# A change to a kernel

A Trainium2 kernel in raw Bass. Each change is traced through the code before it is run; then its result is given, and at the end why.

## The kernel

This version passes the check below. Parts that the changes do not touch are left out, as marked.

~~~python
from contextlib import ExitStack
import numpy as np
import concourse.bass as bass
from concourse import mybir
P = 128
F32, F16, BF16, I32 = mybir.dt.float32, mybir.dt.float16, mybir.dt.bfloat16, mybir.dt.int32
ALU = mybir.AluOpType
ACT = mybir.ActivationFunctionType
AX = mybir.AxisListType.X
SX, SW = 16.0, 1024.0
SH = 256.0
SN, SE, SHE = 8.0, 256.0, 64.0
# ... lines 13 to 20 left out
def linker(eng, sem, base=0):
    n = [0]
    def link(ins, reg=None, met=None):
        n[0] += 1
        ins.then_inc(sem, 1)
        if reg is None:
            eng.wait_ge(sem, base + n[0])
        else:
            hold(eng, reg, sem, base + n[0], met)
    link.n = n
    return link
def build(nc, x, xT, itokA, itokC, Wi0, Wi1, Wo, sWi0, sWi1, sWo, g0, g1T, gamma0, beta0, routerT, guT, dnT,
          cW1, cb1T, cW2, cb2, cgammaT, cbetaT, w1T, b1T, w2T, b2, out):
    NB, S, D = x.shape
    TOK = NB * S
    NT = TOK // P
    TB = S // P
    KD = D // P
    NEA, _, F = Wi0.shape
    FC = F // P
    PAIRS = FC // 2
    NP = 2 * PAIRS
    E, _, F2 = guT.shape
    FE = F2 // 2
    KE = FE // P
    NL, _, A = cW1.shape
    TOPK = 2
    NBLK = (TOPK * TOK + E * (P - 1)) // P
    UNR = 3
# ... lines 50 to 56 left out
    PHASES = [(0, 9, 4), (9, 17, 6), (17, NBLK, NB)]
# ... lines 58 to 64 left out
    with ExitStack() as ctx:
# ... lines 66 to 69 left out
        def sem(name):
            return ctx.enter_context(nc.semaphore(name))
# ... lines 72 to 78 left out
        hid_hl = sb("hid_hl", [P, 2, 2, 2, S], F16)
# ... lines 80 to 99 left out
        itC = sb("itC", [1, NB], I32)
# ... lines 101 to 129 left out
        tab = book[:, 0:4 * NBLK]
        tab_i = tab.bitcast(I32)
        o = 4 * NBLK
        be_i, src_i = (book[0:1, o + n * NBLK:o + (n + 1) * NBLK].bitcast(I32) for n in range(2))
# ... lines 134 to 159 left out
        halves = [pb(f"psum_half{i}", [P, 4, 512]) for i in range(2)]
        pG = [halves[0][:, i, :] for i in range(2)]
        pL = [halves[0][:, 2 + i, :] for i in range(2)]
        pD = halves[1][:, 0:2, :]
        pM, pR = halves[1][:, 2, :], halves[1][:, 3, :]
# ... lines 165 to 177 left out
        up_done, dn_done = sem("up_done"), sem("dn_done")
# ... lines 179 to 248 left out
        def load_entry(sp, i, u):
# ... lines 250 to 253 left out
            sp.dma_start(tab[:, bass.ds(j * 4, 4)], place_dram[bass.ds(row, P), :]).then_inc(tab_in[u], 16)
# ... lines 255 to 265 left out
        def cond_sp(sp):
            sp.dma_start(itA[0:1, :], itokA.rearrange("(a n) -> a n", a=1)).then_inc(ids_in, 16)
            sp.dma_start(itC[0:1, :], itokC.rearrange("(a n) -> a n", a=1)).then_inc(ids_in, 16)
# ... lines 269 to 384 left out
        def norm_root(pool, g, lk):
# ... lines 386 to 389 left out
            nc.gpsimd.tensor_tensor(nmr, zero2, vpe, ALU.subtract).then_inc(rstd_done, 1)
# ... lines 391 to 398 left out
        def place_rows(pool, n):
            pool.wait_ge(pads_stored, 16)
            pool.wait_ge(placed, n + 1)
            nc.gpsimd.tensor_tensor(vals_i[:, :, 2:4], vals_i[:, :, 2:4],
                                    batch_rows[:, 0:1].unsqueeze(2).to_broadcast([P, GA, 2]), ALU.add).then_inc(pool_route, 1)
# ... lines 404 to 408 left out
        def cond_pool(pool, held, gather):
# ... lines 410 to 415 left out
            link(nc.gpsimd.affine_select(out=ident[:, :], in_=ident[:, :], compare_op=ALU.not_equal, fill=1.0,
                                         base=0, pattern=[[-1, P]], channel_multiplier=1))
            upper = xnT[:, 0, 0:P]
            link(nc.gpsimd.affine_select(out=upper, in_=ones[:, :], compare_op=ALU.is_gt, fill=0.0,
                                         base=0, pattern=[[1, P]], channel_multiplier=-1))
# ... lines 421 to 444 left out
            def iteration(i):
# ... lines 446 to 456 left out
                if i == NB - 1:
                    pool.wait_ge(xn_stored, 16 * PHASES[0][2])
                    pool.wait_ge(up_done, (NB - 1) * NP + PAIRS)
# ... lines 460 to 465 left out
        def move_out(act, dst, count):
            act.wait_ge(dn_done, count)
            nc.scalar.activation(dst[:, :, :], pD[:, :, 0:D], ACT.Copy, scale=1.0 / (SH * SW)).then_inc(ev_done, 1)
# ... lines 469 to 479 left out
        def cond_act(act):
            def early(n):
                src, hi, lo, scale = early_piece(n)
                act.wait_ge(early_arrived[n], 32 if EARLY[n][0] == "x" else 16)
                nc.scalar.activation(hi, src, ACT.Copy, scale=scale).then_inc(early_hi, 1)
            def iteration(i):
                first = isinstance(i, int) and i == 0
                for p in range(NP):
# ... lines 488 to 504 left out
                    for u in pieces_of(i)[p]:
                        src, hi, lo, scale, arrived, loads = conv_piece(u, i)
                        act.wait_ge(arrived, loads * 16)
                        if u == 2 and not first:
                            act.wait_ge(up_done, i * NP)
                        if u == 4 and not first:
                            act.wait_ge(dn_done, i * NP)
                        if u == 6 and first:
                            act.wait_ge(early_lo, 10)
                        nc.scalar.activation(hi, src, ACT.Copy, scale=scale).then_inc(conv_hi, 1)
                    act.wait_ge(h_done, n + 1)
                    if not (first and p < 2):
                        act.wait_ge(dn_done, n - 1)
                    nc.scalar.activation(hid_hl[:, q, 0], hid[:, :, :], ACT.Copy).then_inc(hh_done, 1)
# ... lines 519 to 531 left out
        def gate_dve(dve, held, slot, g, lk):
# ... lines 533 to 542 left out
            if slot == 2:
# ... lines 544 to 548 left out
                nc.vector.tensor_scalar(dl2, logit2, mx1, None, ALU.subtract).then_inc(dlt_done, 1)
# ... lines 550 to 565 left out
        def logits_dve(dve, g, lk):
# ... lines 567 to 572 left out
            v.tensor_tensor(lg, lg, m2.unsqueeze(2).to_broadcast([P, TB, E]), ALU.subtract).then_inc(shift_done, 1)
# ... lines 574 to 621 left out
        def table_dve(dve, step, phase, lk):
# ... lines 623 to 625 left out
            late = int(phase > 0)
            cmp, sel = (at[late][:, 0:n * E].rearrange("p (j e) -> p j e", e=E) for at in (cmp_at, sel_at))
            before = sel_at[late][:, 0:(E + 1) * E].rearrange("p (a e) -> p a e", e=E)
            by_j = iota_j[0:1, 0:n].unsqueeze(2).to_broadcast([1, n, E])
            def over_j(ap):
                return ap.unsqueeze(1).to_broadcast([1, n, E])
# ... lines 632 to 635 left out
            if step == "counts":
# ... lines 637 to 640 left out
                if phase:
                    lk(v.tensor_tensor(free_e, nbf_e, used[:, 0:E], ALU.subtract))
                    free = free_e
                lk(v.tensor_tensor(before, ecap[0:1, :].unsqueeze(2).to_broadcast([1, E + 1, E]),
                                   ecap[0:1, 0:E].unsqueeze(1).to_broadcast([1, E + 1, E]), ALU.is_gt))
                lk(v.tensor_tensor(before, before, free.unsqueeze(1).to_broadcast([1, E + 1, E]), ALU.mult))
                lk(v.tensor_reduce(from_e, before, AX, ALU.add))
                if phase:
                    lk(v.tensor_tensor(val_e, used, from_e, ALU.subtract))
# ... lines 650 to 659 left out
            if step == "blocks":
                exp_f = lg_row[:, 0:n]
                lk(v.tensor_tensor(cmp, over_j(from_e[:, 1:E + 1]), by_j, ALU.is_le))
                lk(v.tensor_tensor(step_e, val_e[:, 1:E + 1], val_e[:, 0:E], ALU.subtract))
                lk(v.tensor_tensor(sel, cmp, over_j(step_e), ALU.mult))
                lk(v.tensor_reduce(exp_f, cmp, AX, ALU.add))
                lk(v.tensor_scalar(be_i[:, first:end], exp_f, float(E - 1), None, ALU.min))
# ... lines 667 to 669 left out
        def cond_dve(dve, held, first_split):
            def early(n):
                src, hi, lo, scale = early_piece(n)
                dve.wait_ge(early_hi, n + 1)
                nc.vector.scalar_tensor_tensor(lo, src, scale, hi, ALU.mult, ALU.subtract).then_inc(early_lo, 1)
            for n in range(PRO):
                early(n)
            def iteration(i):
                first = isinstance(i, int) and i == 0
                second = isinstance(i, int) and i == 1
                last = isinstance(i, int) and i == NB - 1
                lk = linker(dve, dve_link, (i - 1) * DVE_LINKS)
                for p in range(NP):
                    n = i * NP + p
# ... lines 684 to 687 left out
                    nc.vector.scalar_tensor_tensor(hid[:, :, :], pL[q][:, :].rearrange("p (c s) -> p c s", c=2),
# ... lines 689 to 692 left out
                    def split():
                        dve.wait_ge(hh_done, n + 1)
                        nc.vector.tensor_tensor(hid_hl[:, q, 1], hid[:, :, :], hid_hl[:, q, 0],
                                                ALU.subtract).then_inc(hl_done, 1)
                    soon = p == PAIRS + 1 or (last and p == NP - 1)
# ... lines 698 to 701 left out
                    for u in pieces_of(i)[p]:
                        src, hi, lo, scale, arrived, loads = conv_piece(u, i)
                        dve.wait_ge(conv_hi, converted(i, u))
                        nc.vector.scalar_tensor_tensor(flat3(lo), src, scale, flat3(hi),
                                                       ALU.mult, ALU.subtract).then_inc(conv_lo, 1)
# ... lines 707 to 716 left out
                    if last and p == NP - 1:
# ... lines 718 to 732 left out
        def gate_pe(pe, held, step, g):
            if step == "columns":
# ... lines 735 to 739 left out
                for c in range(2 * KD):
                    src = (E_out if c < KD else S_out)[0:1, 0, (c % KD) * P:(c % KD + 1) * P]
                    last = nc.tensor.transpose(pR[:, c:c + 1], src, ident[0:1, 0:1])
                last.then_inc(gt_done, 1)
            if step == "hidden":
                pe.wait_ge(gprod_done, g + 1)
                nc.tensor.matmul(pR[:, 0:D], ones[:, :], gprod, start=True, stop=True).then_inc(hg_done, 1)
            if step == "transpose":
                pe.wait_ge(xn_ready, g + 1)
                for t in range(TB):
                    for k in range(KD):
                        last = nc.tensor.transpose(pM[:, k * S + t * P:k * S + (t + 1) * P],
                                                   XN[:, t, k * P:(k + 1) * P], ident[:, :])
                last.then_inc(xnt_done, 1)
            if step == "logits":
                pe.wait_ge(xnTc_done, g + 1)
                for t in range(TB):
                    for k in range(KD):
                        last = nc.tensor.matmul(pM[:, t * E:(t + 1) * E], xnT[:, k, t * P:(t + 1) * P],
# ... lines 759 to 781 left out
        def cond_pe(pe, held, first_rows):
            def up(i, p):
                q, s = p % 2, p // PAIRS
                n = i * NP + p
                if not (isinstance(i, int) and i == 0 and p < 2):
# ... lines 787 to 791 left out
                tok = bass.ds(i * S, S)
                for c in range(2):
                    f = slice((2 * (p % PAIRS) + c) * P, (2 * (p % PAIRS) + c + 1) * P)
                    for bank, j in ((pG[q], 0), (pL[q], 2)):
                        o = bank[:, c * S:(c + 1) * S]
                        wh, wl = ffn_w(s, j), ffn_w(s, j + 1)
                        for k in range(KD):
                            nc.tensor.matmul(o, wh[:, k, f], XTh[:, k, tok], start=(k == 0), stop=False)
                            nc.tensor.matmul(o, wh[:, k, f], XTl[:, k, tok], start=False, stop=False)
                            last = nc.tensor.matmul(o, wl[:, k, f], XTh[:, k, tok], start=False,
                                                    stop=(k == KD - 1))
                last.then_inc(up_done, 1)
            def down(i, p):
                q, s = p % 2, p // PAIRS
                n = i * NP + p
                pe.wait_ge(hl_done, n + 1)
                if p == 0 and not (isinstance(i, int) and i == 0):
                    pe.wait_ge(ev_done, i * 2)
                if p == PAIRS:
                    pe.wait_ge(ev_done, i * 2 + 1)
                    pe.wait_ge(conv_lo, converted(i, 4))
                if p == PAIRS + 2:
                    pe.wait_ge(conv_lo, converted(i, 5))
                woh, wol = ffn_w(s, 4), ffn_w(s, 5)
                for t in range(TB):
                    ts = slice(t * P, (t + 1) * P)
                    for c in range(2):
                        f = 2 * (p % PAIRS) + c
                        hh, hl = hid_hl[:, q, 0, c, ts], hid_hl[:, q, 1, c, ts]
                        nc.tensor.matmul(pD[:, t, 0:D], hh, woh[:, f, :],
                                         start=(p % PAIRS == 0 and c == 0), stop=False)
                        nc.tensor.matmul(pD[:, t, 0:D], hh, wol[:, f, :], start=False, stop=False)
                        last = nc.tensor.matmul(pD[:, t, 0:D], hl, woh[:, f, :], start=False,
                                                stop=(p % PAIRS == PAIRS - 1 and c == 1))
                last.then_inc(dn_done, 1)
            def iteration(i):
                first = isinstance(i, int) and i == 0
                second = isinstance(i, int) and i == 1
                for p in range(NP):
# ... lines 831 to 833 left out
                    if p >= LAG:
                        if first and p - LAG in (0, 2):
                            pe.wait_ge(early_lo, 8 + (p - LAG) // 2)
                        down(i, p - LAG)
                    elif not first:
                        down(i - 1, NP - LAG + p)
# ... lines 840 to 850 left out
            keep_warm(pe, pM, 14)
            pe.wait_ge(early_lo, 1)
            keep_warm(pe, pM, 6)
# ... lines 854 to 859 left out
            down(NB - 1, NP - 2)
            first_rows()
            down(NB - 1, NP - 1)
        mix = ffn_area[:, 0:12 * nw // 2].bitcast(F32)
        xg = [mix[:, u * D:(u + 1) * D] for u in range(UNR)]
        orow = [mix[:, (UNR + u) * D:(UNR + u + 1) * D] for u in range(UNR)]
# ... lines 866 to 873 stand in the diff
                             "hth_done", "htl_done", "dnb_done", "out_ready"))
        mix_link = sem("mix_link")
        NI = NBLK // UNR
        adapt = ffn_area[:, :].bitcast(F32)
        base = 2 * UNR * D + KD * P
        per = KD * A + D + 2 * KD
        aRows = adapt[:, base:base + NB * per].rearrange("p (b v) -> p b v", b=NB)
        aW1 = aRows[:, :, 0:KD * A].rearrange("p b (k a) -> p b k a", k=KD)
        aW2 = aRows[0:A + 1, :, KD * A:KD * A + D]
        aGam = aRows[:, :, KD * A + D:KD * A + D + KD]
        aBet = aRows[:, :, KD * A + D + KD:per]
        base += NB * per
        aB1 = adapt[0:A, base:base + NB]
# ... lines 887 to 892 stand in the diff
        aH = adapt[0:A + 1, base:base + S]
        assert base + S <= 12 * nw // 2, (base + S, 12 * nw // 2)
        X = stage[:, :, :].rearrange("p a b -> p (a b)").rearrange("p (n d) -> p n d", n=NT)
        w1_in = xt_area[:, 0:2 * KD * F].bitcast(F32).rearrange("p (k f) -> p k f", k=KD)
# ... lines 897 to 902 stand in the diff
        one_row = sem("one_row")
        rank_rows = moe_dram[0:TOPK * TOK, :].rearrange("(r b t p) d -> p b r t d", r=TOPK, t=TB, p=P)
        OWN = 2
        rank_in = [[sem(f"rank_in{b}_{r}") for r in range(TOPK)] for b in range(OWN)]
# ... lines 907 to 912 left out
        wq_link, wt_ready, wt_done, wd_ready, wd_done, w_scaled = (sem(n) for n in (
            "wq_link", "wt_ready", "wt_done", "wd_ready", "wd_done", "w_scaled"))
# ... lines 915 to 922 left out
        pW = pM
# ... lines 924 to 926 left out
        def top_of(dve, link, bank, n, top, diag, t_done, d_ready):
            dve.wait_ge(t_done, 1)
            link(nc.vector.tensor_reduce(top, bank[0:n, 0:P], AX, ALU.max))
            nc.vector.tensor_scalar(diag, ident[0:n, 0:n], top, None, ALU.mult).then_inc(d_ready, 1)
        def step_of(dve, link, bank, n, full, step, inv, d_done):
            dve.wait_ge(d_done, 1)
            link(nc.vector.tensor_copy(full, bank[:, P:P + n]))
            link(nc.vector.tensor_scalar(step, full, 1e-6, 1.0 / 127.0, ALU.max, ALU.mult))
            link(nc.vector.reciprocal(inv, step))
        def turn_max(pe, part, bank, n, t_ready, t_done):
            pe.wait_ge(t_ready, 1)
            nc.tensor.transpose(bank[0:n, 0:P], part, ident[:, :]).then_inc(t_done, 1)
        def spread_max(pe, diag, bank, n, d_ready, d_done):
            pe.wait_ge(d_ready, 1)
            nc.tensor.matmul(bank[:, P:P + n], ones[0:n, :], diag, start=True, stop=True).then_inc(d_done, 1)
        SHOWN = -(-PHASES[1][1] // UNR) * UNR
        def moe_pool(pool):
            held = pool.alloc_register("held_pool")
            def gather_shown(j):
# ... lines 946 to 951 left out
                nc.gpsimd.indirect_dma_start(xg[j % UNR], None, xn_dram[0:known, :], bass.IndirectOffsetOnAxis(
                    ap=tab_i[:, 4 * j + 3:4 * j + 4], axis=0)).then_inc(xg_in[j % UNR], 16)
            def scatter_shown(j):
                pool.wait_ge(out_ready, j + 1)
                nc.gpsimd.indirect_dma_start(moe_dram, bass.IndirectOffsetOnAxis(
                    ap=tab_i[:, 4 * j + 2:4 * j + 3], axis=0), orow[j % UNR], None).then_inc(moe_stored[j % UNR], 16)
            def gather(i, u, links):
# ... lines 959 to 961 left out
                nc.gpsimd.tensor_copy(tok_col[:, u:u + 1], tab_i[:, bass.ds(j * 4 + 3, 1)]).then_inc(mix_link, 1)
                hold(pool, held, mix_link, links, (consts, 10))
                nc.gpsimd.indirect_dma_start(xg[u], None, xn_dram, bass.IndirectOffsetOnAxis(
                    ap=tok_col[:, u:u + 1], axis=0)).then_inc(xg_in[u], 16)
            def scatter(i, u, links):
                j = i * UNR + u
                pool.wait_ge(moe_stored[u], i * 16)
                nc.gpsimd.tensor_copy(dest_col[:, u:u + 1], tab_i[:, bass.ds(j * 4 + 2, 1)]).then_inc(mix_link, 1)
                pool.wait_ge(mix_link, links)
                hold(pool, held, out_ready, j + 1, (consts, 10))
                nc.gpsimd.indirect_dma_start(moe_dram, bass.IndirectOffsetOnAxis(
                    ap=dest_col[:, u:u + 1], axis=0), orow[u], None).then_inc(moe_stored[u], 16)
# ... lines 974 to 977 left out
            for j in range(SHOWN):
                if j + UNR + 1 < SHOWN + UNR:
# ... lines 980 to 996 left out
                if j == 10:
                    place_rows(pool, 3)
                    scatter_places(range(0, 4))
                if j == 11:
# ... lines 1001 to 1014 stand in the diff
            def split_x(j):
                act.wait_ge(xt_done, j + 1)
                nc.scalar.activation(xgT[:, 0], pX[:, 0:D].rearrange("p (k s) -> p k s", k=KD), ACT.Copy,
                                     scale=SN).then_inc(xh_done, 1)
            def emit(j):
                act.wait_ge(dnb_done, j + 1)
                if j >= UNR:
# ... lines 1022 to 1028 stand in the diff
                if not last:
                    split_x(j + 1)
                if isinstance(j, int) and 0 < j < SHOWN:
                    emit(j - 1)
                if isinstance(j, int) and j == 2:
# ... lines 1034 to 1055 stand in the diff
            for n, part in enumerate(w2q):
                nc.scalar.activation(part, w2_in[:, n * 4:(n + 1) * 4, :], ACT.Copy, bias=-MAGIC)
        def moe_sp(sp):
            store_xn = cond_sp(sp)
# ... lines 1060 to 1062 left out
            for k in range(KD):
                sp.dma_start(w1_in[:, k, :], w1T.rearrange("(k p) f -> p k f", p=P)[:, k]).then_inc(ffn1_in, 16)
            for c in range(0, FC, FC // 2):
                sp.dma_start(w2_in[:, c:c + FC // 2], w2T.rearrange("(c p) d -> p c d", p=P)[:, c:c + FC // 2]
# ... lines 1067 to 1088 stand in the diff
                sp.wait_ge(moe_stored[u], NI * 16)
            for b in range(RB):
                load_rows(sp, b)
        def moe_dve(dve):
            def split_x(j):
                dve.wait_ge(xh_done, j + 1)
                nc.vector.scalar_tensor_tensor(xgT[:, 1], pX[:, 0:D].rearrange("p (k s) -> p k s", k=KD), SN,
                                               xgT[:, 0], ALU.mult, ALU.subtract).then_inc(xl_done, 1)
            def emit(i, u):
                dve.wait_ge(dnb_done, i * UNR + u + 1)
                if not (isinstance(i, int) and i == 0):
                    dve.wait_ge(moe_stored[u], i * 16)
                nc.vector.tensor_scalar(orow[u], pD[:, 0, 0:D], 1.0 / (SHE * SE), None,
# ... lines 1102 to 1120 stand in the diff
            route_dve(dve, "probs", 2, rl)
            route_dve(dve, "first", 2, rl)
            gl = linker(dve, dve_link, (NB - 1) * DVE_LINKS)
            def finish_rows():
                dve.wait_ge(rstd_done, NB)
                dve.wait_ge(res_done, NB)
                for t in range(TB):
                    rl(nc.vector.tensor_scalar(XN[:, t, :], XN[:, t, :], mv[:, t, 0:1], rstd[:, t:t + 1],
                                               ALU.subtract, ALU.mult))
                gb = gam[:, :].unsqueeze(1).to_broadcast([P, TB, D])
                bb = bet[:, :].unsqueeze(1).to_broadcast([P, TB, D])
# ... lines 1132 to 1137 left out
            def between(j):
# ... lines 1139 to 1166 left out
                    table_dve(dve, "read", 2, tl)
                if j == 11:
                    table_dve(dve, "counts", 2, tl)
                if j == 12:
# ... lines 1171 to 1177 stand in the diff
            halves_of_w = [w1_in[:, k, :] for k in range(KD)] + [
                w2_in[:, c:c + FC // 2, :].rearrange("p c d -> p (c d)") for c in range(0, FC, FC // 2)]
            def weight_max(n):
                lk(nc.vector.tensor_reduce(wpart[:, n:n + 1], halves_of_w[n], AX, ALU.max, apply_absolute_value=True))
            for u in range(UNR):
                block(NI - 3, u)
# ... lines 1184 to 1186 left out
            block(NI - 2, 0)
            weight_max(3)
            block(NI - 2, 1)
            nc.vector.tensor_reduce(wmax, wpart.rearrange("p (w h) -> p w h", h=2), AX, ALU.max).then_inc(wt_ready, 1)
            block(NI - 2, 2)
            top_of(dve, lk, pW, 2, wtop, wdiag, wt_done, wd_ready)
            block(NI - 1, 0)
            step_of(dve, lk, pW, 2, wall, wstep, winv, wd_done)
            for j, w in enumerate((w1_in, w2_in)):
                nc.vector.tensor_scalar(w, w, winv[:, j:j + 1], MAGIC, ALU.mult, ALU.add).then_inc(w_scaled, 1)
                block(NI - 1, j + 1, last=(j == 1))
            emit(NI - 1, UNR - 1)
# ... lines 1199 to 1201 left out
        def moe_pe(pe):
            def transpose_x(i, u):
                pe.wait_ge(xg_in[u], i * 16 + 16)
                if not (isinstance(i, int) and i * UNR + u == 0):
                    pe.wait_ge(xl_done, i * UNR + u)
                for k in range(KD):
                    last = nc.tensor.transpose(pX[:, k * P:(k + 1) * P], xg[u][:, k * P:(k + 1) * P], ident[:, :])
                last.then_inc(xt_done, 1)
            def gate_up(i, u):
                j = i * UNR + u
# ... lines 1212 to 1219 stand in the diff
                        nc.tensor.matmul(bank[:, :], xgT[:, 0, k, :], wh, start=(k == 0), stop=False)
                        nc.tensor.matmul(bank[:, :], xgT[:, 1, k, :], wh, start=False, stop=False)
                        last = nc.tensor.matmul(bank[:, :], xgT[:, 0, k, :], wl, start=False, stop=(k == KD - 1))
                    last.then_inc(gu_done, 1)
            def transpose_h(j):
                pe.wait_ge(hm_done, j + 1)
                if not (isinstance(j, int) and j == 0):
                    pe.wait_ge(htl_done, j)
                for k in range(KE):
                    last = nc.tensor.transpose(pH[:, k * P:(k + 1) * P], hm[:, k * P:(k + 1) * P], ident[:, :])
                last.then_inc(ht_done, 1)
# ... lines 1231 to 1258 stand in the diff
                pe.wait_ge(gelu_done, NB * NP)
                transpose_x(0, 0)
            cond_pe(pe, held, first_rows)
            pe.wait_ge(table_ready, 1)
            pe.reg_load(expert[0], be_i[0:1, 0:1])
            pe.wait_ge(h_done, NB * NP)
            pe.wait_ge(conv_lo, NB * NCONV)
            for j in range(SHOWN):
                if j + 1 in (PHASES[1][0], PHASES[2][0]):
                    pe.wait_ge(table_ready, 2 if j + 1 == PHASES[1][0] else 3)
# ... lines 1269 to 1275 stand in the diff
                block(NI - 2, u)
            turn_max(pe, wmax, pW, 2, wt_ready, wt_done)
            block(NI - 1, 0)
            spread_max(pe, wdiag, pW, 2, wd_ready, wd_done)
            for u in range(1, UNR):
                block(NI - 1, u, last=(u == UNR - 1))
            down(NI - 1, UNR - 1)
            keep_warm(pe, pR, 38)
# ... lines 1284 to 1296 left out
        pT2, pA, pT3 = pR, pG[1], [pG[0], pL[0]]
# ... lines 1298 to 1315 left out
        def adapt_act(act):
            for step in range(-1, NB + 3):
                b = step
                if 0 <= b < NB:
# ... lines 1320 to 1322 left out
                    nc.scalar.activation(aH[0:A, :], pA[0:A, 0:S], ACT.Relu, bias=aB1[:, b:b + 1]).then_inc(relu_done, 1)
                b = step + 1
                if b < NB:
# ... lines 1326 to 1328 left out
                    nc.scalar.activation(x2T, pT2.rearrange("p (k s) -> p k s", k=KD), ACT.Copy).then_inc(t2c_done, 1)
# ... lines 1330 to 1337 left out
                if 0 <= b < NB:
                    act.wait_ge(t3_done, b + 1)
                    for k in range(KD):
                        last = nc.scalar.activation(x3T[:, k, b * S:(b + 1) * S], pT3[b % 2][:, k * S:(k + 1) * S],
                                                    ACT.Identity, bias=aBet[:, b, k:k + 1], scale=aGam[:, b, k:k + 1])
# ... lines 1343 to 1345 left out
        def adapt_dve(dve):
            v = nc.vector
            st = stats[:, :].rearrange("p (n s) -> p n s", s=6)
            for step in range(-1, NB + 4):
# ... lines 1350 to 1374 left out
                if 0 <= b < NB:
# ... lines 1376 to 1381 left out
                    else:
                        for n in range(b * TB, (b + 1) * TB):
                            v.tensor_scalar(X3[:, n, :], X3[:, n, :], mvv[:, n, 0:1], rstd_all[:, n:n + 1],
                                            ALU.subtract, ALU.mult).then_inc(nrm2_dve, 1)
# ... lines 1386 to 1396 left out
        def adapt_pe(pe):
            pe.wait_ge(one_row, 1)
            for step in range(-1, NB + 3):
                b = step
                if b == 0:
                    keep_warm(pe, pL[1], 2)
                if 0 <= b < NB:
# ... lines 1404 to 1406 left out
                    for k in range(KD):
                        last = nc.tensor.matmul(pA[0:A, 0:S], aW1[:, b, k, :], x2T[:, k, :],
# ... lines 1409 to 1421 left out
                if 0 <= b < NB:
                    if b >= NB - 3:
                        keep_warm(pe, pL[1], 2)
# ... lines 1425 to 1435 left out
                if step == NB + 2:
                    keep_warm(pe, pL[1], 4)
                b = step
                if 0 <= b < NB:
# ... lines 1440 to 1442 left out
                    for t in range(TB):
                        last = nc.tensor.matmul(pD[:, t, 0:D], aH[:, t * P:(t + 1) * P], aW2[:, b, :],
# ... lines 1445 to 1448 left out
        HT = TOK // 2
# ... lines 1450 to 1469 left out
        acc = [halves[t // 8][:, (t % 8) // 2, (t % 2) * D:(t % 2 + 1) * D] for t in range(NT)]
        def gelu_ready(f, hi):
            return sum(b - a for g, a, b in GELU[:[n for n, p in enumerate(GELU) if p[0] == f and p[2] == hi][0] + 1])
# ... lines 1473 to 1481 left out
        def bias_parts(pool):
# ... lines 1483 to 1485 left out
            for n in range(3):
                lk(nc.gpsimd.tensor_copy(b2_parts[n], left))
                if n < 2:
                    lk(nc.gpsimd.tensor_tensor(b2_left, left, b2_parts[n], ALU.subtract))
                    left = b2_left
            nc.gpsimd.memset(b2_left[:, 0:1], 0.0).then_inc(b2_done, 1)
        def ffn1_pool(pool):
            for n, b in enumerate(BY_POOL):
# ... lines 1494 to 1496 left out
        def ffn1_act(act):
            nc.scalar.activation(tiny[:, 52:53], iota_p[:, :], ACT.Gelu)
            act.wait_ge(r1_done, 1)
            nc.scalar.activation(x3q[:, :, 0:CH], x3T[:, :, 0:CH], ACT.Copy, bias=-MAGIC).then_inc(q1_act, 1)
            act.wait_ge(s1_done, 1)
            for n, (f, a, b) in enumerate(GELU):
                if n == 1:
                    act.wait_ge(r1_done, 3)
                    nc.scalar.activation(x3q[:, :, 2 * CH:3 * CH], x3T[:, :, 2 * CH:3 * CH], ACT.Copy,
                                         bias=-MAGIC).then_inc(q1_act, 1)
                act.wait_ge(mm1_done, MM1.index((f, (b - 1) // 2)) + 1)
                nc.scalar.activation(h_all[:, f, a * CH:b * CH],
                                     halves[f % 2][:, a:b, :].rearrange("p b n -> p (b n)"),
                                     ACT.Gelu, bias=b1s[:, f:f + 1], scale=s1).then_inc(g_done, b - a)
            for u in ON_ACT:
# ... lines 1512 to 1515 left out
                for b in SCALED_AT.get(u, ()):
                    act.wait_ge(s2_done, 1)
                    act.wait_ge(acc_done, b + 1)
                    bank = halves[b // 4][:, b % 4, :].rearrange("p (t d) -> p t d", t=TB)
                    nc.scalar.activation(X3[:, b * TB:(b + 1) * TB, :], bank, ACT.Copy, scale=s2).then_inc(sc_done, 1)
# ... lines 1521 to 1524 left out
        def ffn1_dve(dve):
# ... lines 1526 to 1534 left out
            def back_x(c):
                dve.wait_ge(r1_done, c + 1)
                v.tensor_scalar(x3q[:, :, c * CH:(c + 1) * CH], x3T[:, :, c * CH:(c + 1) * CH], MAGIC, None,
                                ALU.subtract).then_inc(q1_dve, 1)
# ... lines 1539 to 1554 left out
            def grid_h(u):
                f, c = UNITS[u]
                part = h_all[:, f, c * HT:(c + 1) * HT]
                v.tensor_scalar(part, part, hinv, MAGIC, ALU.mult, ALU.add).then_inc(rh_done, 1)
            def back_h(u):
                f, c = UNITS[u]
                dve.wait_ge(rh_done, u + 1)
                v.tensor_scalar(hq[:, f, c * HT:(c + 1) * HT], h_all[:, f, c * HT:(c + 1) * HT], MAGIC, None,
                                ALU.subtract).then_inc(qh_dve, 1)
# ... lines 1564 to 1570 left out
            for b in BY_DVE:
                dve.wait_ge(acc_done, b + 1)
                bank = halves[b // 4][:, b % 4, :].rearrange("p (t d) -> p t d", t=TB)
                v.scalar_tensor_tensor(X3[:, b * TB:(b + 1) * TB, :], bank, s2, X[:, b * TB:(b + 1) * TB, :],
                                       ALU.mult, ALU.add).then_inc(o_done, 1)
        def max_everywhere(pe, part, bank, rdy, dn):
            pe.wait_ge(rdy, 1)
            nc.tensor.matmul(bank[:, 0:P], part.to_broadcast([P, P]), ident[:, :], start=True, stop=True).then_inc(dn, 1)
# ... lines 1579 to 1686 left out
~~~

## The check

Each version is built for the chip and then run in the instruction-level simulator with its race detector on. The run must end, and the outputs must be finite and agree with the reference within bounds. A version can fail by a data race, a semaphore race, a deadlock, NaN or inf, wrong values, a read of memory that it has not written, or a refusal by the build. The simulator fills memory that was never written with NaN and refuses most reads of bytes that still belong to an earlier tile.

## Change 1, to the kernel above

~~~diff
--- before.py
+++ after.py
@@ -866,8 +866,20 @@
         sg = gelu_g[:, :, :].rearrange("p c s -> p (c s)")
         hm = hid[:, :, :].rearrange("p c s -> p (c s)")
         xgT = mix[:, 2 * UNR * D:2 * UNR * D + KD * P].bitcast(F16).rearrange("p (h k s) -> p h k s", h=2, k=KD)
-        hT = hid_hl[:, 0].rearrange("p h c s -> p h (c s)").rearrange("p h (k s) -> p h k s", k=KE)
+        hT_near = hid_hl[:, 0].rearrange("p h c s -> p h (c s)").rearrange("p h (k s) -> p h k s", k=KE)
         pX, pH = pG[1], pL[1]
+        TURNED = range(NBLK - UNR * 5, NBLK - 2)
+        up_banks = [pL[0], halves[1][:, 1, :], pR]
+        turned_in = [sem(f"turned_in{u}") for u in range(UNR)]
+        X_LOOP = TURNED.start // UNR
+        def is_turned(j):
+            return not isinstance(j, int) or j in TURNED
+        def up_bank(j, u):
+            return up_banks[u] if is_turned(j) else pL[0]
+        def out_of(j):
+            if not isinstance(j, int) or j - 2 in TURNED:
+                return 2 if not isinstance(j, int) or j - 1 in TURNED else 2
+            return None if j - 1 in TURNED else 1
         xg_in, moe_stored = [sem(f"xg_in{u}") for u in range(UNR)], [sem(f"moe_stored{u}") for u in range(UNR)]
         xt_done, xh_done, xl_done, gu_done, silu_done, hm_done, ht_done, hth_done, htl_done, dnb_done, out_ready = (
             sem(n) for n in ("xt_done", "xh_done", "xl_done", "gu_done", "silu_done", "hm_done", "ht_done",
@@ -887,6 +899,7 @@
         base += NB
         RB = 4
         rr = adapt[:, base:base + RB * TOPK * TB * D].rearrange("p (q r t d) -> p q r t d", q=RB, r=TOPK, t=TB)
+        h_at = [adapt[:, base + n * KE * P:base + (n + 1) * KE * P].bitcast(F16) for n in range(2 * UNR)]
         base += RB * TOPK * TB * D
         x2T = adapt[:, base:base + KD * S].rearrange("p (k s) -> p k s", k=KD)
         base += KD * S
@@ -897,6 +910,10 @@
         w2_in = xt_area[:, 2 * KD * F:].bitcast(F32).rearrange("p (c d) -> p c d", c=FC)
         b1_sb = tiny[:, 44:44 + FC]
         b2_sb = gam[:, :]
+        h_split = [h_at[u].rearrange("p (h f) -> p h f", h=2) for u in range(UNR)]
+        h_turned = [h_at[UNR + u].rearrange("p (h k s) -> p h k s", h=2, k=KE) for u in range(UNR)]
+        def hT_of(j, u):
+            return h_turned[u] if is_turned(j) else hT_near
         adapt_in, ffn1_in = sem("adapt_in"), sem("ffn1_in")
         FFN1_LOADS = 16 * (KD + 2 + 2 + NB)
         rows_in = [sem(f"rows_in{q}") for q in range(RB)]
@@ -1001,14 +1018,14 @@
                     scatter_places(range(4, GA))
                 if j:
                     scatter_shown(j - 1)
-            scatter_shown(SHOWN - 1)
             I0 = SHOWN // UNR
             with pool.Fori(I0, NI - 1) as i:
                 for u in range(UNR):
                     gather(i + 1, u, (i - I0) * 2 * UNR + 2 * u + 1)
-                    scatter(i, u, (i - I0) * 2 * UNR + 2 * u + 2)
-            for u in range(UNR):
-                scatter(NI - 1, u, (NI - 1 - I0) * 2 * UNR + u + 1)
+                    scatter(i if u else i - 1, (u - 1) % UNR, (i - I0) * 2 * UNR + 2 * u + 2)
+            for n in range(UNR + 1):
+                j = (NI - 1) * UNR + n - 1
+                scatter(j // UNR, j % UNR, (NI - 1 - I0) * 2 * UNR + n + 1)
             nc.gpsimd.memset(aH[A:A + 1, :], 1.0).then_inc(one_row, 1)
             pool.wait_ge(one_row, 1)
         def moe_act(act):
@@ -1022,7 +1039,7 @@
                     act.wait_ge(moe_stored[j % UNR], j // UNR * 16)
                 nc.scalar.activation(orow[j % UNR], pD[:, 0, 0:D], ACT.Copy,
                                      scale=1.0 / (SHE * SE)).then_inc(out_ready, 1)
-            def block(j, last=False):
+            def block(j, u, last=False):
                 act.wait_ge(gu_done, 2 * j + 1)
                 nc.scalar.activation(sg, pG[0][:, :], ACT.Silu,
                                      scale=tab[:, bass.ds(j * 4, 1)]).then_inc(silu_done, 1)
@@ -1034,22 +1051,28 @@
                     turned_out(act, NB - 2)
                 if isinstance(j, int) and j == 6:
                     turned_out(act, NB - 1)
-                act.wait_ge(ht_done, j + 1)
-                nc.scalar.activation(hT[:, 0], pH[:, :].rearrange("p (k s) -> p k s", k=KE),
-                                     ACT.Copy).then_inc(hth_done, 1)
+                if is_turned(j):
+                    if not isinstance(j, int) or j - UNR in TURNED:
+                        act.wait_ge(dnb_done, j - UNR + 1)
+                    act.wait_ge(hm_done, j + 1)
+                    nc.scalar.activation(h_split[u][:, 0], hm, ACT.Copy).then_inc(hth_done, 1)
+                else:
+                    act.wait_ge(ht_done, j + 1 if j < TURNED.start else j + 1 - len(TURNED))
+                    nc.scalar.activation(hT_near[:, 0], pH[:, :].rearrange("p (k s) -> p k s", k=KE),
+                                         ACT.Copy).then_inc(hth_done, 1)
             cond_act(act)
             split_x(0)
             act.wait_ge(y_done, NB - 1)
             move_out(act, E_out, NB * NP)
             nc.scalar.activation(tiny[:, 52:53], ones[:, 0:1], ACT.Silu)
             normalise(act, NB - 2)
-            for j in range(SHOWN):
-                block(j)
-            with act.Fori(SHOWN // UNR, NI - 1) as i:
+            for j in range((X_LOOP + 1) * UNR):
+                block(j, j % UNR)
+            with act.Fori(X_LOOP + 1, NI - 1) as i:
                 for u in range(UNR):
-                    block(i * UNR + u)
+                    block(i * UNR + u, u)
             for u in range(UNR):
-                block((NI - 1) * UNR + u, last=(u == UNR - 1))
+                block((NI - 1) * UNR + u, u, last=(u == UNR - 1))
             act.wait_ge(w_scaled, 1)
             nc.scalar.activation(w1q, w1_in, ACT.Copy, bias=-MAGIC)
             act.wait_ge(w_scaled, 2)
@@ -1067,22 +1090,32 @@
                              ).then_inc(ffn1_in, 16)
             sp.dma_start(b1_sb, b1T).then_inc(ffn1_in, 16)
             sp.dma_start(b2_sb, b2.partition_broadcast(P)).then_inc(ffn1_in, 16)
+            def adapter(b, part=None):
+                n = sp.value_load(itC[0:1, bass.ds(b, 1)], min_val=0, max_val=NL - 1)
+                one = bass.ds(n, 1)
+                at = bass.ds(b, 1)
+                if part != 1:
+                    sp.dma_start(aW1[:, at], cW1[one, :, :].rearrange("l (k p) a -> p l k a", p=P)).then_inc(adapt_in, 16)
+                    sp.dma_start(aW2[0:A, at, :], cW2[one, :, :].rearrange("l a d -> a l d")).then_inc(adapt_in, 16)
+                    sp.dma_start(aW2[A:A + 1, at, :], cb2[one, :].unsqueeze(0)).then_inc(adapt_in, 16)
+                if part != 0:
+                    sp.dma_start(aB1[:, at], cb1T[one, :, :].rearrange("l a o -> (l a) o")).then_inc(adapt_in, 16)
+                    sp.dma_start(aGam[:, at, :], cgammaT[one, :, :].rearrange("l p k -> p l k")).then_inc(adapt_in, 16)
+                    sp.dma_start(aBet[:, at, :], cbetaT[one, :, :].rearrange("l p k -> p l k")).then_inc(adapt_in, 16)
+            sp.wait_ge(dn_done, NB * NP)
+            with sp.Fori(0, NB // 2) as b:
+                adapter(b)
             load_table(sp, 2)
             sp.wait_ge(res_stored, 16 * NB)
             for b in range(NB):
                 t = slice(b * TB, (b + 1) * TB)
                 sp.dma_start(X[:, t, :], res_dram.rearrange("(n p) d -> p n d", p=P)[:, t]).then_inc(ffn1_in, 16)
-            sp.wait_ge(dn_done, NB * NP)
-            with sp.Fori(0, NB) as b:
-                n = sp.value_load(itC[0:1, bass.ds(b, 1)], min_val=0, max_val=NL - 1)
-                one = bass.ds(n, 1)
-                at = bass.ds(b, 1)
-                sp.dma_start(aW1[:, at], cW1[one, :, :].rearrange("l (k p) a -> p l k a", p=P)).then_inc(adapt_in, 16)
-                sp.dma_start(aW2[0:A, at, :], cW2[one, :, :].rearrange("l a d -> a l d")).then_inc(adapt_in, 16)
-                sp.dma_start(aW2[A:A + 1, at, :], cb2[one, :].unsqueeze(0)).then_inc(adapt_in, 16)
-                sp.dma_start(aB1[:, at], cb1T[one, :, :].rearrange("l a o -> (l a) o")).then_inc(adapt_in, 16)
-                sp.dma_start(aGam[:, at, :], cgammaT[one, :, :].rearrange("l p k -> p l k")).then_inc(adapt_in, 16)
-                sp.dma_start(aBet[:, at, :], cbetaT[one, :, :].rearrange("l p k -> p l k")).then_inc(adapt_in, 16)
+            for n, j in enumerate(TURNED):
+                u = j % UNR
+                sp.wait_ge(htl_done, j + 1)
+                sp.dma_start_transpose(h_turned[u].rearrange("p h k s -> p (h k) s"), h_at[u]).then_inc(turned_in[u], 16)
+                if n < NB:
+                    adapter(NB // 2 + n // 2, n % 2)
             sp.wait_ge(adapt_in, 6 * 16 * NB)
             sp.wait_ge(ffn1_in, FFN1_LOADS)
             for u in range(UNR):
@@ -1102,19 +1135,27 @@
                                         ALU.mult).then_inc(out_ready, 1)
             def block(i, u, first=False, last=False, between=None):
                 j = i * UNR + u
+                if not isinstance(j, int) or j - 1 in TURNED:
+                    dve.wait_ge(htl_done, j)
                 dve.wait_ge(silu_done, j + 1)
                 dve.wait_ge(gu_done, 2 * j + 2)
-                nc.vector.scalar_tensor_tensor(hm, pL[0][:, :], tab[:, bass.ds(j * 4 + 1, 1)], sg,
+                nc.vector.scalar_tensor_tensor(hm, up_bank(j, u), tab[:, bass.ds(j * 4 + 1, 1)], sg,
                                                ALU.mult, ALU.mult).then_inc(hm_done, 1)
                 if not last:
                     split_x(j + 1)
-                if not first and not between:
-                    emit(i if u else i - 1, (u - 1) % UNR)
+                back = out_of(j)
+                if not first and not between and back:
+                    emit(i if u >= back else i - 1, (u - back) % UNR)
+                if last:
+                    emit(i, u - 1)
                 if between:
                     between(j)
                 dve.wait_ge(hth_done, j + 1)
-                nc.vector.tensor_tensor(hT[:, 1], pH[:, :].rearrange("p (k s) -> p k s", k=KE), hT[:, 0],
-                                        ALU.subtract).then_inc(htl_done, 1)
+                if is_turned(j):
+                    nc.vector.tensor_tensor(h_split[u][:, 1], hm, h_split[u][:, 0], ALU.subtract).then_inc(htl_done, 1)
+                else:
+                    nc.vector.tensor_tensor(hT_near[:, 1], pH[:, :].rearrange("p (k s) -> p k s", k=KE), hT_near[:, 0],
+                                            ALU.subtract).then_inc(htl_done, 1)
             held = dve.alloc_register("held_dve")
             tl, rl = cond_dve(dve, held, lambda: split_x(0))
             g = NB - 1
@@ -1171,7 +1212,9 @@
                     table_dve(dve, "blocks", 2, tl)
             for j in range(SHOWN):
                 block(j // UNR, j % UNR, first=(j == 0), between=between)
-            with dve.Fori(SHOWN // UNR, NI - 3) as i:
+            for j in range(SHOWN, (X_LOOP + 1) * UNR):
+                block(j // UNR, j % UNR)
+            with dve.Fori(X_LOOP + 1, NI - 3) as i:
                 for u in range(UNR):
                     block(i, u)
             lk = linker(dve, wq_link)
@@ -1212,8 +1255,8 @@
                 e = pe.snap(expert[u], min_val=0, max_val=E - 1)
                 pe.wait_ge(xl_done, j + 1)
                 if not (isinstance(j, int) and j == 0):
-                    pe.wait_ge(hm_done, j)
-                for h, bank in enumerate((pG[0], pL[0])):
+                    pe.wait_ge(silu_done if is_turned(j) and (not isinstance(j, int) or j - 1 in TURNED) else hm_done, j)
+                for h, bank in enumerate((pG[0], up_bank(j, u))):
                     for k in range(KD):
                         wh = GUh[:, k, bass.ds(e, 1), h * FE:(h + 1) * FE].rearrange("p e f -> p (e f)")
                         wl = GUl[:, k, bass.ds(e, 1), h * FE:(h + 1) * FE].rearrange("p e f -> p (e f)")
@@ -1231,28 +1274,41 @@
             def down(i, u):
                 j = i * UNR + u
                 e = pe.snap(expert[u % UNR], min_val=0, max_val=E - 1)
-                pe.wait_ge(htl_done, j + 1)
+                if is_turned(j):
+                    pe.wait_ge(turned_in[u], (i - X_LOOP) * 16 + 16)
+                else:
+                    pe.wait_ge(htl_done, j + 1)
                 if not (isinstance(j, int) and j == 0):
                     pe.wait_ge(out_ready, j)
                 for k in range(KE):
                     wh = DNh[:, k, bass.ds(e, 1), :].rearrange("p e d -> p (e d)")
                     wl = DNl[:, k, bass.ds(e, 1), :].rearrange("p e d -> p (e d)")
                     o = pD[:, 0, 0:D]
-                    nc.tensor.matmul(o, hT[:, 0, k, :], wh, start=(k == 0), stop=False)
-                    nc.tensor.matmul(o, hT[:, 1, k, :], wh, start=False, stop=False)
-                    last = nc.tensor.matmul(o, hT[:, 0, k, :], wl, start=False, stop=(k == KE - 1))
+                    nc.tensor.matmul(o, hT_of(j, u)[:, 0, k, :], wh, start=(k == 0), stop=False)
+                    nc.tensor.matmul(o, hT_of(j, u)[:, 1, k, :], wh, start=False, stop=False)
+                    last = nc.tensor.matmul(o, hT_of(j, u)[:, 0, k, :], wl, start=False, stop=(k == KE - 1))
                 last.then_inc(dnb_done, 1)
             def block(i, u, first=False, last=False, between=()):
                 j = i * UNR + u
                 gate_up(i, u)
                 for step, b in between:
                     gate_pe(pe, held, step, b)
+                late = out_of(j) != 1
+                def next_expert():
+                    pe.reg_load(expert[(u + 1) % UNR], be_i[0:1, bass.ds(j + 1, 1)])
                 if not last:
-                    pe.reg_load(expert[(u + 1) % UNR], be_i[0:1, bass.ds(j + 1, 1)])
+                    if not late:
+                        next_expert()
                     transpose_x(i + 1 if u == UNR - 1 else i, (u + 1) % UNR)
-                if not first:
+                back = out_of(j)
+                if not first and back:
+                    down(i if u >= back else i - 1, (u - back) % UNR)
+                if not last and late:
+                    next_expert()
+                if last:
                     down(i, u - 1)
-                transpose_h(j)
+                if not is_turned(j):
+                    transpose_h(j)
             held = pe.alloc_register("held_pe")
             expert = [pe.alloc_register(f"expert{u}") for u in range(UNR)]
             def first_rows():
@@ -1269,7 +1325,9 @@
                 if j == 1:
                     pe.wait_ge(ev_done, 2 * NB)
                 block(j // UNR, j % UNR, first=(j == 0), between=STEPS_IN.get(j, []))
-            with pe.Fori(SHOWN // UNR, NI - 2) as i:
+            for j in range(SHOWN, (X_LOOP + 1) * UNR):
+                block(j // UNR, j % UNR)
+            with pe.Fori(X_LOOP + 1, NI - 2) as i:
                 for u in range(UNR):
                     block(i, u)
             for u in range(UNR):
~~~

### Trace

1. Hunks in order.
- Names: `hT` becomes `hT_near`. New are `TURNED`, three `up_banks` (`pL[0]`, `halves[1][:, 1, :]`, `pR`), `turned_in[u]`, `X_LOOP`, `out_of`.
- `h_at`: six fp16 buffers over `rr`. `h_split` is the first three, `h_turned` the last three.
- Pool: scatters run one block later than before.
- ACT: turned blocks copy `hm` to `h_split[u][:, 0]`; the loop starts at `X_LOOP + 1`.
- SP: `adapter` is hoisted and split, and one DMA transpose is issued per turned block.
- DVE: `emit` lags by two, the subtract reads `hm`, and there is an extra `htl_done` wait.
- PE: `gate_up` wait and bank, `down` lag and wait, and the order of the expert load change; `transpose_h` is skipped when turned.

2. Sizes. `acc` puts 16 tiles of width D in eight banks, giving D=256 and TOK=2048. The two-chunk 512-wide bank gives S=256, NB=8, TB=2, KD=2. `bank[:, :]` is written over FE, giving FE=512 and KE=4. E is not printed; E=8 gives NBLK=5112//128=39, a multiple of 3, so NI=13. SHOWN=18, TURNED=24..36 (13 blocks), X_LOOP=8. Loops: PE i=9,10; DVE i=9; ACT i=9..11. All symbolic j lie in 27..35, so `is_turned` being True for a symbolic j is right.

3. Space of `h_at`: six times 512 fp32 = 3072, against `rr` with 4·2·2·256 = 4096. It stays inside `rr`. `load_rows` into `rr` follows `sp.wait_ge(moe_stored[u], NI * 16)` for every u, so every down product has been consumed. The earlier owner is the conditional FFN weights; SP waits `dn_done` at NB*NP, and ACT and DVE reach j=24 long after those matmuls. No overlap in time.

4. `out_of`: j=24 gives 1 (down 23); j=25 gives None; j=26 gives 2 (down 24); 27..38 give 2, so j=38 runs down 36 and then, by `if last`, down 37. Down 38 follows. Index form with back=2: u=2→(i,0), u=1→(i-1,2), u=0→(i-1,1), all j-2. DVE emits 17 at j=18, 23 at 24, 24 at 26, ..., 36 and 37 at 38, then 38. ACT emits 0..16. Each block is emitted once.

5. Does the expert register get overwritten before its down? Block j loads `expert[(u+1)%3]`, and down(j-2) uses that same register. `late` puts the load after the down. At j=24 it is early: it loads expert[1] while down 23 uses expert[2]. At j=25 it loads expert[2], whose down 23 was issued. At j=37, down 35 uses expert[2] before the load for 38. Closed.

6. Up banks. `gate_up(j)` waits `silu_done` ≥ j in place of `hm_done` when turned after turned. Bank u was last read by hm(j-3). Silu(j-1) on ACT comes after ACT block j-2, which for turned blocks waits `hm_done` ≥ j-1, covering hm(j-3). j=27: block 25 waited 26, covering hm(24). j=25 and 26 take fresh banks: `halves[1][:, 1, :]` is the second half of pD, and MoE down uses only `pD[:, 0, 0:D]`; pR's gate work is in shown blocks. j=24, 37 and 38 use `hm_done` ≥ j with `pL[0]`. `pG[0]` is covered by `silu_done`. pW is pM, a different bank. No collision.

7. `hm` and `sg`. DVE writes hm(j+1) after its own `hth_done` ≥ j+1, so ACT's read is finished; its own subtract read is covered by `dve.wait_ge(htl_done, j)` for j=25..37. At j=38 the preceding reader is PE's transpose of 37, covered by `hth_done`. Silu(j+1) overwrites sg after ACT's `hm_done` ≥ j+1. The subtract's reads of `hm` and of the high half follow `hth_done`, which itself followed `hm_done`.

8. `h_split[u]` reuse at j=27: ACT waits `dnb_done` ≥ 25, so down 24 is complete, and it had waited `turned_in[0]` ≥ 16, so the DMA has read its source. `h_turned[u]` rewrite: SP waits `htl_done` ≥ 28, which follows that ACT wait, so PE has read the old contents. Two transposes never share a `turned_in` in flight. Counts: down 36 waits (12-8)·16+16=80, and u=0 has 24,27,30,33,36, five transposes, 80. Down 35 waits 64, with four (26,29,32,35).

9. Transpose operand: [128, 1024] fp16 in, [128, 8, 128] out, column block h·4+k. Two-byte dtype, 128 partitions and SBUF destination fit the Trainium skill's DMA page for an SP issue. Offsets: 1792 fp32, then 8·(2A+260), then 8, all multiples of 32 bytes, and each buffer is 2048 bytes. Which other queue might transpose is not printed; the visible lines have only SP. `hT_of(j,u)[:, h, k, :]` is then hidden index on partitions and token along s, the same layout as `hT_near`.

10. Is there a cycle? ACT block j needs down(j-3), issued in PE block j-1. That needs the transpose of j-3 and `out_ready` ≥ j-3, from emit(j-4) in DVE block j-2. DVE block j needs down(j-2) from PE block j, which needs `htl_done` ≥ j-1 and emit(j-3) in DVE block j-1. All point backward. At the tail, DVE `top_of` after 35 waits for `turn_max`, which follows PE block 35, needing emit 32 (DVE 34). `spread_max` follows PE block 36, needing emit 33 (DVE 35). At 38, emit 37 needs down 37, which needs emit 36 just before it. No cycle.

11. Non-turned tail: ACT at 37 waits `ht_done` ≥ 25, at 38 ≥ 26; PE makes 24 transposes before TURNED plus two. `hT_near` for 38 is written after transpose_h(38), which PE issues after down 37. The Trainium skill's TensorE page says matmuls complete in program order, so down 37's reads are over. pH for 38 waits `htl_done` ≥ 38.

12. Pool: the shown loop scatters 0..16; loop i=6..11 scatters 17 first, then up to 34; the tail has j=35..38. Links: six per trip; the tail starts at 37 and ends at 40. scatter(5,2) waits `moe_stored[2]` ≥ 80, from blocks 2,5,8,11,14. The gather of j+3 still precedes scatter j-1, so transpose_x is never starved by a later emit.

13. SP: the first Fori makes four full adapters; n=0..7 makes halves 0 and 1 for batches 4..7. The total is 8·6·16, matching the final wait. All `ffn1_in` loads are issued before the transpose loop, so a DVE wait on them cannot hang. `load_table(sp, 2)` now follows the `dn_done` wait; the final down needs nothing of phase 2. Nine `value_load` sites replace one; the register budget is not printed.

14. Weighing: no fault is found. The riskiest access is ACT's rewrite of `h_split[u]` under the DMA transpose, closed by `act.wait_ge(dnb_done, j - UNR + 1)` together with PE's `turned_in` wait. The residual risk is builder limits on registers, semaphores or the transpose operand form. The forecast is a pass.

Verdict before the run: it passes the check (chance of passing: 81 in 100).

### Result

The version passed the check. It also gave the right result on a Trainium2 chip.

## Why change 1 passed

A near version failed with a data race:

~~~text
PsumBankConflict: PSUM bank conflict (core 0): DVE READ(psum_half1) and the earlier PE WRITE(psum_half1) both use PSUM bank 6, partitions 0-31, and nothing orders them: the earlier instruction is PE instruction #3462 and engine DVE is only synchronized with PE instructions through #3447.
Prior Instruction I-11579 :  PE Matmult wait:S[wt_ready]>=1 out=[dt.float32@psum_half1_set+1024:[[2048, 2], [1, 128]]] in=[dt.float32@ident_set:[[128, 128], [1, 128]], dt.float32@spread_set:[[64, 128], [1, 2]]] start_tensor_calc=True stop_tensor_calc=True is_transpose=True tile_size=(128, 32) tile_position=(0, 0)  update:S[wt_done]++1
[cut]
~~~

From that version to this one:

~~~diff
--- before.py
+++ after.py
@@ -870,5 +870,5 @@
         pX, pH = pG[1], pL[1]
         TURNED = range(NBLK - UNR * 5, NBLK - 2)
-        up_banks = [pL[0], halves[1][:, 1, :], pM]
+        up_banks = [pL[0], halves[1][:, 1, :], pR]
         turned_in = [sem(f"turned_in{u}") for u in range(UNR)]
         X_LOOP = TURNED.start // UNR
~~~

The place most easily broken is the third entry of `up_banks`. Counting D=256, 16 tiles, E=8 (not printed) gives NBLK=39, NI=13 and `TURNED` 24..36, so block 35 (u=2) uses that entry.

DVE raises `wt_ready` before `block(NI - 2, 2)`, which is block 35. PE runs `turn_max(pe, wmax, pW, 2, wt_ready, wt_done)` right after its own block 35. Nothing there waits for DVE's read of block 35's up product, the `scalar_tensor_tensor` into `hm`. `pW = pM`, so with `pM` as the third bank both use bank 6. The message's PE instruction is that transpose: `wait:S[wt_ready]>=1`, writing `psum_half1_set+1024`. The DVE instruction is cut, but the code leaves only that `hm` read: `top_of` reads the bank only after `wt_done`, DVE's reads of the third bank for earlier blocks come before it raises `wt_ready`, and the one changed line moves only the up product's bank.

`up_banks = [pL[0], halves[1][:, 1, :], pR]` moves the read to bank 7. The late `keep_warm(pe, pR, 38)` follows `down(NI - 1, UNR - 1)`, which waits `htl_done` for block 38, later than DVE's read of block 35.

The rule is in the message and in the Trainium skill's PSUM page: two engines on one bank and quadrant must be ordered, or the chip raises `PSUM_COLLISION` if both access it at once. The near version on a chip: not run.

The trace in hindsight. The forecast was right. Step 6 decided it: "pW is pM, a different bank" is exactly the separation that the near version loses, though the step did not trace `wt_ready` against block 35, nor the late `keep_warm` on `pR`. Steps 4, 8, 10, 11 and 12 recount correctly: down 36 waits 80, the tail links are 37 to 40. Step 2 rested on a guessed E=8. Step 6's "pR's gate work is in shown blocks" rested on the left-out `STEPS_IN`, and step 13 on the unseen body of `load_table`. The pass settles step 9's operand form for the build, and step 13's register budget; the chip run gave the right result too.

To carry over. When a change spreads a matmul output over further PSUM banks, list every alias of each new bank (here `pW = pM`) and check that each PE write through an alias waits for a semaphore raised after the other engine's last read of that bank.
